# A change to a kernel

A Trainium2 kernel in raw Bass. Each change is traced through the code before it is run; then its result is given, and at the end why.

## The inputs

From the reference program:

~~~python
kernel_name = 'mk_gnn_preln_d2_gnn_r8_1de512'
~~~

The reference program's inputs, by name, type and shape:

~~~text
x: float32 [6250, 64]
src: int32 [200000]
dst: int32 [200000]
edge_type_32: int32 [200000]
edge_weight: float32 [200000]
L0_gnn_weight: float32 [4, 64, 64]
L0_gnn_w_comp: float32 [32, 4]
L0_gnn_bias: float32 [64]
L1_gnn_W1_l: float32 [64, 32]
L1_gnn_b1: float32 [32]
L1_gnn_W1_r: float32 [64, 32]
L1_gnn_W2_l: float32 [32, 64]
L1_gnn_b2: float32 [64]
L1_gnn_W2_r: float32 [32, 64]
~~~

## The kernel

This version passes the check below. Parts that the changes do not touch are left out, as marked.

~~~python
from contextlib import ExitStack
import concourse.bass as bass
from concourse import mybir
def gnn_kernel(nc, x, src, dst, etype, weight_e, w_basis, w_comp, bias,
               w1_l, b1, w1_r, w2_l, b2, w2_r, out):
    f32, bf16, i32, u32 = mybir.dt.float32, mybir.dt.bfloat16, mybir.dt.int32, mybir.dt.uint32
    f16, f8 = mybir.dt.float16, mybir.dt.float8e4
    ALU, ACT, AX = mybir.AluOpType, mybir.ActivationFunctionType, mybir.AxisListType.X
    P = 128
    N, D = x.shape
    E = src.shape[0]
    NB, NR = w_basis.shape[0], w_comp.shape[0]
    HID = w1_l.shape[1]
    EPS = 1e-5
    TPG = 4
    WIN = 24
    U = 8
    SUB = 128
    BLK = -(-E // (P * SUB))
    FULL_T = E // SUB
    REST = E - FULL_T * SUB
    GROUPS = -(-(-(-E // SUB)) // (TPG * U)) * U
    STEPS = GROUPS // U
    GB = P // TPG
    GALL = BLK * GB
    TALL = BLK * P
    NBLK = -(-N // P)
    NREST = N - (NBLK - 1) * P
    ACCW = NBLK * P + WIN
    XMAX = -(-N // WIN)
    XN = N // P
    XREST = N - XN * P
    KEYS_AFTER = 2
    XH = (XN + 2) // 2
    ST = U * TPG
    PAD = 1_000_000
    WD = 8
    WCOL = WD * NBLK
    WVIS = 3
    WPS = 2 * U
    NW = WPS * STEPS
    WP, WC = 112, NW // 112
    HW = WPS // 2
    HDST = HW * WD
    HALVES = 2 * STEPS
    EXACT = 16
    CH = 8
    FULLC = HALVES // CH
    RESTH = HALVES - FULLC * CH
    NBUF = 3
    TRIPS = FULLC // NBUF
    H3W = 3 * HID + 1
    HROW = 112
    assert XN + 1 == NBLK and 0 < XREST < P and NR * TPG == P and D == 64 and WP * WC == NW and NW * WD == NBLK * P
    assert CH * HDST == 512 and TRIPS * NBUF == FULLC and RESTH > 0
    tables = [nc.dram_tensor(f"table{k}", (N, D), f32).ap() for k in range(3)]
    meta_dram = nc.dram_tensor("meta_dram", (2, GALL), i32).ap()
    tiles_dram = nc.dram_tensor("tiles_dram", (2, TALL), f32).ap()
    keys_dram = nc.dram_tensor("keys_dram", (TALL, SUB * 2), f32).ap()
    start_dram = nc.dram_tensor("start_dram", (NW,), i32).ap()
    types_dram = nc.dram_tensor("types_dram", ((STEPS + 2) * ST * SUB,), i32).ap()
    early_dram = nc.dram_tensor("early_dram", (HALVES + 4, HROW, HDST), f32).ap()
    a_dram = nc.dram_tensor("a_dram", (HALVES + 3, P, NBLK * HDST // 2), bf16).ap()
    with ExitStack() as ctx:
        def sb(name, shape, dt):
            return ctx.enter_context(nc.sbuf_tensor(name, shape, dt))
        def sem(name):
            return ctx.enter_context(nc.semaphore(name))
        a_words = CH * NBLK * HDST // 4
        arena_rows = sb("arena_rows", [P, a_words], f32)
        def in_arena(arena, n, dt):
            return arena[:, n * TALL:(n + 1) * TALL].bitcast(dt)
        dst_rows, src_rows, wgt_rows = (in_arena(arena_rows, n, dt).rearrange("p (b e) -> p b e", e=SUB)
                                        for n, dt in enumerate((i32, i32, f32)))
        edge_rows_f = sb("edge_rows_f", [P, 2, BLK, SUB], f32)
        dst_rows_f, src_rows_f = edge_rows_f[:, 0, :, :], edge_rows_f[:, 1, :, :]
        arena_cols = sb("arena_cols", [P, a_words], f32)
        dst_rel, src_cols, wgt_cols = (in_arena(arena_cols, n, f32) for n in range(3))
        arena_coef = sb("arena_coef", [P, (STEPS + 1) * ST * NB], f32)
        low_high = sb("low_high", [P, 3, 16], f32)
        low_high_t = sb("low_high_t", [BLK, 2, GB], f32)
        meta_t = sb("meta_t", [BLK, 2, GB], i32)
        tables_i = sb("tables_i", [33, 2 * GALL], i32)
        meta = tables_i[0:1, :].rearrange("p (k g) -> p k g", k=2)
        starts = tables_i[32:33, 0:NW]
        shift = sb("shift", [P, XMAX], f32)
        types = sb("types", [P, U * SUB], i32)
        types_hot = sb("types_hot", [P, U * SUB], bf16)
        no_type = sb("no_type", [64, ((STEPS + 2) * ST * SUB - E) // 64], i32)
        thr_i = sb("thr_i", [P, WC], i32)
        thr = sb("thr", [P, 3, WC], f32)
        tile_cnt = sb("tile_cnt", [P, WC], f32)
        tile_cnt_i = sb("tile_cnt_i", [P, WC], i32)
        edge_cnt = sb("edge_cnt", [P, WC], f32)
        start_i = sb("start_i", [P, WC], i32)
        arena_win = sb("arena_win", [P, NW + WVIS * (P + WCOL) + WCOL // 2], f32)
        win_used = [0]
        def in_arena_win(n, dt):
            win_used[0] += n
            return arena_win[:, win_used[0] - n:win_used[0]].bitcast(dt)
        wbase = in_arena_win(NW, f32)
        iota_l = sb("iota_l", [P, P], f16)
        iota_q = sb("iota_q", [P, WCOL], f16)
        keys = sb("keys", [P, WPS, WVIS, 2], f32)
        key_rel = sb("key_rel", [P, 2, 2, WVIS], f32)
        row_hot = in_arena_win(WVIS * P, bf16).rearrange("p (j v c) -> p j v c", j=2, v=WVIS)
        col_hot = in_arena_win(WVIS * WCOL, bf16).rearrange("p (j v c) -> p j v c", j=2, v=WVIS)
        above = in_arena_win(WCOL // 2, bf16)
        a_half = edge_rows_f[:, :, :, :].rearrange("p a b e -> p (a b e)")[:, 0:NBLK * HDST // 2].bitcast(f8).rearrange(
            "p (h b d) -> p h b d", h=2, b=NBLK)
        above_sum = sb("above_sum", [P, NW], f32)
        base_bc = above_sum[:, 0:GALL].bitcast(i32)
        neg_exact = sb("neg_exact", [P, 1], f32)
        faults = sb("faults", [P, 8], f32)
        fault_i = sb("fault_i", [1, 1], i32)
        ones = sb("ones", [P, 1], f32)
        from_parts = sb("from_parts", [H3W, HID + 1], f32)
        rel_i = sb("rel_i", [P, 1], i32)
        rel_of_p = sb("rel_of_p", [P, 1], f32)
        comp_f = sb("comp_f", [P, TPG * NB], f32)
        comp_r = sb("comp_r", [P, TPG * NB], f32)
        comp_parts = sb("comp_parts", [P, 3, TPG * NB], bf16)
        ident = sb("ident", [P, P], f32)
        iota_i = sb("iota_i", [P, WIN], i32)
        iota = sb("iota", [P, WIN], f32)
        idx = sb("idx", [P, U, TPG], i32)
        rows = sb("rows", [P, U, TPG, D], f32)
        hot = sb("hot", [P, 2, TPG, WIN], f32)
        wts = sb("wts", [P, 2, TPG, NB, WIN], f32)
        x_rel = sb("x_rel", [P, TPG], f32)
        x_hot = sb("x_hot", [P, TPG, WIN], f32)
        x_wts = sb("x_wts", [P, TPG, NB, WIN], f32)
        acc = sb("acc", [P, 2, ACCW], f32)
        keys_all = arena_coef[:, 0:2 * TALL].rearrange("p (b e k) -> p b e k", e=SUB, k=2)
        scratch = arena_coef[:, 2 * TALL:3 * TALL]
        wbase_i = arena_coef[:, 3 * TALL:3 * TALL + NW].bitcast(i32)
        iota_w_i = arena_coef[:, 3 * TALL + NW:3 * TALL + NW + WCOL].bitcast(i32)
        iota_l_i = arena_coef[:, 3 * TALL + NW + WCOL:3 * TALL + NW + WCOL + P].bitcast(i32)
        tile_high = arena_win[:, NW:NW + TALL]
        shift_i = arena_rows[:, a_words - XMAX:a_words].bitcast(i32)
        rows_flat = rows[:, :, :, :].rearrange("p u t d -> p (u t d)")
        blk_of_i = arena_cols[:, 0:TALL].bitcast(i32)
        tiles_t = rows_flat[0:BLK, 0:2 * P].rearrange("p (k t) -> p k t", k=2)
        key_rows = arena_rows[0:WP, 0:WC * SUB * 2].rearrange("p (c f) -> p c f", f=SUB * 2)
        norm_mid = arena_rows[:, 0:NBLK * D].rearrange("p (j d) -> p j d", d=D)
        xb = arena_rows[:, 0:NBLK * D].rearrange("p (b d) -> p b d", d=D)
        PW = (NBLK * H3W + 1) // 2
        parts1 = arena_rows[:, NBLK * D:NBLK * D + PW].bitcast(bf16)[:, 0:NBLK * H3W].rearrange(
            "p (b c) -> p b c", c=H3W)
        sums_st = acc[:, 1, 0:NBUF * 512].rearrange("p (n c) -> p n c", n=NBUF)
        hid_t = acc[0:HID, 1, NBUF * 512:(NBUF + 1) * 512]
        hid_at = (NBUF + 1) * 512
        hid_c, rest_c = (acc[:, 1, hid_at + n * 4 * HID:hid_at + (n + 1) * 4 * HID].rearrange(
            "p (q c) -> p q c", c=HID) for n in range(2))
        parts_at = hid_at + 8 * HID
        early_ld = acc[:, 1, parts_at + PW:parts_at + PW + NBUF * 512].rearrange("p (n c) -> p n c", n=NBUF)
        parts2 = acc[:, 1, parts_at:parts_at + PW].bitcast(bf16)[:, 0:NBLK * H3W].rearrange(
            "p (b c) -> p b c", c=H3W)
        node_rows_a = sb("node_rows_a", [P, XN + 2, D], f32)
        xa = node_rows_a[:, 0:NBLK, :]
        g_rows = node_rows_a[:, 0:NBLK, :]
        NT = FULL_T + 1
        tile_rows = node_rows_a[0:1, :, :].rearrange("p j d -> p (j d)")[:, 0:2 * NT].rearrange(
            "p (k t) -> p k t", k=2)
        xc = sb("xc", [P, NBLK, D], f32)
        right1 = xc[:, 0:NBLK, 0:HID]
        centred = edge_rows_f[:, :, :, :].rearrange("p a b e -> p (a b e)")[:, 0:NBLK * D].rearrange(
            "p (b d) -> p b d", d=D)
        blk_used = [NBLK * HDST // 2]
        def in_edge_rows(n):
            blk_used[0] += n
            assert blk_used[0] <= 2 * BLK * SUB
            return edge_rows_f[:, :, :, :].rearrange("p a b e -> p (a b e)")[:, blk_used[0] - n:blk_used[0]]
        blk_x = in_edge_rows(2 * D).rearrange("p (j d) -> p j d", j=2)
        blk_sum = in_edge_rows(4 * P).rearrange("p (j h n) -> p j h n", j=2, h=2)
        blk_rows = in_edge_rows(2 * D).rearrange("p (j d) -> p j d", j=2)
        blk_sq = in_edge_rows(D)
        blk_t = in_edge_rows(2 * P)[0:D, :].rearrange("p (j n) -> p j n", j=2)
        blk_g = in_edge_rows(2 * (HID + 1)).rearrange("p (j d) -> p j d", j=2)
        early_st = in_edge_rows(2 * HDST).rearrange("p (h d) -> p h d", h=2)
        blk_stat = sb("blk_stat", [P, 2, 4], f32)
        eps = sb("eps", [P, 1], f32)
        nodes_i = sb("nodes_i", [1, STEPS - 2], i32)
        stat = sb("stat", [P, 4, NBLK], f32)
        recip_cnt = sb("recip_cnt", [P, NBLK], f32)
        basis_sb = sb("basis_sb", [P, 2, D], f32)
        w1_sb = sb("w1_sb", [D, 2 * HID], f32)
        w2l_sb = sb("w2l_sb", [H3W, D], f32)
        w2r_sb = sb("w2r_sb", [HID, D], f32)
        bias_bc = sb("bias_bc", [P, D], f32)
        b1_bc = sb("b1_bc", [P, HID], f32)
        b2_bc = sb("b2_bc", [P, D], f32)
        ps = ctx.enter_context(nc.psum_tensor("ps", [P, 8, 512], f32))
        blk_banks = [(ps[:, 6, :], ps[:, 7, :]), (ps[:, 0, :], ps[:, 1, :])]
        early_ps = ps[0:H3W, 7, 0:HDST]
        coef = ps[:, 2, ST * NB:2 * ST * NB].rearrange("p (t b) -> p t b", b=NB)
        s_pad = sem("s_pad")
        s_dst = sem("s_dst")
        s_src = sem("s_src")
        s_wgt = sem("s_wgt")
        s_xa = sem("s_xa")
        mid_ready = sem("mid_ready")
        squared = sem("squared")
        s_comp = sem("s_comp")
        s_consts = sem("s_consts")
        types_stored = sem("types_stored")
        types_loaded = sem("types_loaded")
        pool_consts = sem("pool_consts")
        dve_step = sem("dve_step")
        from_parts_step = sem("from_parts_step")
        rows_cast = sem("rows_cast")
        keys_ready = sem("keys_ready")
        keys_stored = sem("keys_stored")
        low_high_ready = sem("low_high_ready")
        low_high_tr = sem("low_high_tr")
        tiles_ready = sem("tiles_ready")
        tiles_stored = sem("tiles_stored")
        tile_high_back = sem("tile_high_back")
        tile_rows_back = sem("tile_rows_back")
        meta_ready = sem("meta_ready")
        meta_stored = sem("meta_stored")
        meta_back = sem("meta_back")
        thr_ready = sem("thr_ready")
        tile_signs = sem("tile_signs")
        tile_cnt_ready = sem("tile_cnt_ready")
        key_rows_in = sem("key_rows_in")
        starts_ready = sem("starts_ready")
        starts_stored = sem("starts_stored")
        starts_back = sem("starts_back")
        tr_done = sem("tr_done")
        dst_copied = sem("dst_copied")
        cols_copied = sem("cols_copied")
        comp_ready = sem("comp_ready")
        types_hot_ready = sem("types_hot_ready")
        coef_mm = sem("coef_mm")
        coef_done = sem("coef_done")
        var_ready = sem("var_ready")
        std_ready = sem("std_ready")
        table_rows_ready = sem("table_rows_ready")
        table_stored = sem("table_stored")
        idx_ready = sem("idx_ready")
        idx_ready_sage = sem("idx_ready_sage")
        gathers_begun = sem("gathers_begun")
        gathered = [sem(f"gathered{u}") for u in range(U)]
        onehot_ready = sem("onehot_ready")
        wts_ready = sem("wts_ready")
        mm_done = sem("mm_done")
        psum_free = sem("psum_free")
        stand_in = sem("stand_in")
        x_step = sem("x_step")
        x_wts_ready = sem("x_wts_ready")
        x_mm_done = sem("x_mm_done")
        sums_ready = sem("sums_ready")
# ... lines 254 to 302 left out
        def node_rows(dram, first, last):
            return dram[first * P:last * P, :].rearrange("(b p) d -> p b d", p=P)
# ... lines 305 to 307 left out
        POOL_CONSTS = 18
        def late_from(c):
            return max(4 * c - 2, 0)
        CONST_DMAS = 16 * (NB + 6 + 3)
        @block.sync
        def _(sp):
# ... lines 314 to 327 left out
            sp.wait_ge(pool_consts, POOL_CONSTS)
            sp.dma_start(types_dram[E:(STEPS + 2) * ST * SUB].rearrange("(a b) -> a b", a=64),
                         no_type[:, :]).then_inc(types_stored, 16)
            def load_types(first_tile):
                rows_t = types_dram[bass.ds(first_tile * SUB, ST * SUB)].rearrange(
                    "(a g t e) -> a t g e", a=1, t=TPG, e=SUB)
                for t in range(TPG):
                    sp.dma_start(types[t * NR:(t + 1) * NR, :].rearrange("p (g e) -> p g e", e=SUB),
                                 rows_t[:, t, :, :].to_broadcast([NR, U, SUB])).then_inc(types_loaded, 16)
# ... lines 337 to 358 left out
            sp.wait_ge(types_hot_ready, 1)
            load_types(ST)
            for h in range(2):
                sp.dma_start(a_dram[HALVES + 1 + h, :, :],
# ... lines 363 to 372 left out
            def load_keys(it, s):
                sp.wait_ge(hots_ready, it * WPS + (s + 1))
                first = sp.snap(regs[s], min_val=0, max_val=FULL_T * SUB + SUB)
                sp.dma_start(keys[:, s, :, :],
                             keys_flat[bass.ds(first * 2, P * WVIS * 2)].rearrange("(p v k) -> p v k", v=WVIS, k=2)
                             ).then_inc(keys_loaded[s], 16)
            def store_half(index, h):
                sp.dma_start(a_dram[bass.ds(index, 1), :, :].rearrange("a p n -> p (a n)"),
                             a_half[:, h, :, :].rearrange("p b d -> p (b d)").bitcast(bf16)).then_inc(a_stored[h], 16)
            def store_early(index, h):
                sp.dma_start(early_dram[bass.ds(index, 1), :, :].rearrange("a p n -> p (a n)"),
                             early_st[0:HROW, h, :]).then_inc(early_stored[h], 16)
            with sp.Fori(0, STEPS) as it:
# ... lines 386 to 394 left out
                sp.wait_ge(types_hot_ready, it + 2)
                load_types((it + 2) * ST)
                sp.wait_ge(win_read, it * WPS + (HW + 2))
                store_half(it * 2 + 1, 0)
# ... lines 399 to 408 left out
            def load_matrix(chunk, buf, halves=CH, first=0):
                src_cols_ = slice(first * HDST // 2, NBLK * HDST // 2)
                sp.dma_start(a_buf[buf][:, 0:halves, :].bitcast(bf16)[:, :, src_cols_],
                             a_dram[bass.ds(chunk * CH + 1, halves), :, src_cols_].rearrange("h p n -> p h n")
                             ).then_inc(a_loaded[buf], 16)
# ... lines 414 to 450 left out
        def _(pool):
# ... lines 452 to 460 left out
            pool.iota(wbase_i[:, :], [[WCOL, NW]], base=0, channel_multiplier=0).then_inc(pool_consts, 1)
            pool.iota(iota_l_i[:, :], [[1, P]], base=0, channel_multiplier=0).then_inc(pool_consts, 1)
            pool.iota(iota_w_i[:, :], [[1, NBLK], [NBLK, WD]], base=0, channel_multiplier=0).then_inc(pool_consts, 1)
            pool.memset(ident[:, :], 0.0).then_inc(pool_consts, 1)
# ... lines 465 to 479 left out
            def gather_group(k, ready, it, u):
                pool.wait_ge(ready, it * U + (GROUPS * max(k - 1, 0) + u + 1))
                pool.wait_ge(mm_done, it * U + (GROUPS * k + u + 1))
                pool.sem_inc(gathers_begun, 1)
                for t in range(TPG):
                    pool.indirect_dma_start(
                        rows[:, u, t, :], None, tables[k],
                        bass.IndirectOffsetOnAxis(ap=idx[:, u, t:t + 1].bitcast(u32), axis=0),
                    ).then_inc(gathered[u], 16)
            def gathers(k, ready):
                with pool.Fori(0, STEPS) as it:
                    for u in range(U):
                        gather_group(k, ready, it, u)
# ... lines 493 to 496 left out
            for c in range(WC):
                pool.indirect_dma_start(
                    key_rows[:, c, :], None, keys_dram,
                    bass.IndirectOffsetOnAxis(ap=tile_cnt_i[0:WP, c:c + 1].bitcast(u32), axis=0),
                ).then_inc(key_rows_in, 16)
# ... lines 502 to 514 left out
        def _(act):
# ... lines 516 to 518 left out
            for t in range(TPG):
                act.dma_start(comp_f[t * NR:(t + 1) * NR, t * NB:(t + 1) * NB], w_comp).then_inc(s_comp, 16)
            for b in range(NB):
                act.dma_start(basis_sb[(b // 2) * D:(b // 2 + 1) * D, b % 2, :], w_basis[b, :, :]).then_inc(s_consts, 16)
            act.dma_start(w1_sb[:, 0:HID], w1_l).then_inc(s_consts, 16)
# ... lines 524 to 534 left out
            def copy_cols(n):
                tile = src_cols if n < 4 else wgt_cols
                q, w = (n % 4) * 512, min(512, TALL - (n % 4) * 512)
                act.wait_ge(tr_done, n + 1)
                act.activation(tile[:, q:q + w], ps[:, n % 6, 0:w], ACT.Copy).then_inc(cols_copied, 1)
# ... lines 540 to 542 left out
            def copy_idx(tile0, u, ready):
                act.activation(idx[:, u, :], src_cols[:, bass.ds(tile0, TPG)], ACT.Copy).then_inc(ready, 1)
# ... lines 545 to 569 left out
            def copy_early(n, it, h):
                act.wait_ge(early_mm, n + 2)
                act.wait_ge(early_stored[h], it * 16 + (16 if h else 32))
                act.sem_inc(copies_begun, 1)
                act.activation(early_st[0:H3W, h, :], early_ps, ACT.Copy).then_inc(early_read, 1)
            def blk_deviation(i, j, b):
                st = blk_stat[:, j, :]
                act.wait_ge(blk_x_ready, i + 1)
                act.sem_inc(copies_begun, 1)
                act.activation(blk_sq[:, :], xb[:, b, :].rearrange("p a d -> p (a d)"), ACT.Copy, scale=-1.0 / D,
                               accum_out=st[:, 0:1]).then_inc(blk_act, 1)
                act.wait_ge(blk_act, i * 2 + 1)
                act.sem_inc(copies_begun, 1)
                act.activation(blk_sq[:, :], xb[:, b, :].rearrange("p a d -> p (a d)"), ACT.Square, bias=st[:, 0:1],
                               accum_out=st[:, 1:2]).then_inc(blk_act, 1)
                act.wait_ge(blk_act, i * 2 + 2)
                act.activation(st[:, 2:3], st[:, 1:2], ACT.Sqrt, bias=eps[:, 0:1], scale=1.0 / D).then_inc(blk_std, 1)
            def blk_transposed(i, j):
                act.wait_ge(blk_tr, i + 1)
                act.activation(blk_t[:, j, :], blk_banks[j][1][0:D, 0:P], ACT.Copy).then_inc(blk_t_ready, 1)
# ... lines 590 to 593 left out
            with act.Fori(0, STEPS) as it:
                for u in range(U):
# ... lines 596 to 619 left out
                    act.wait_ge(mm_done, it * U + (U + u + 1))
                    copy_idx((it + 1) * ST + u * TPG, u, idx_ready)
                act.reg_mov(blk, blk_next)
                act.reg_mov(blk_next, it)
# ... lines 624 to 629 left out
            def copy_sums(n, bank, stage, wide):
                act.wait_ge(conv_mm, n)
                act.activation(sums_st[0:H3W, stage, 0:wide], ps[0:H3W, bank, 0:wide], ACT.Copy).then_inc(conv_read, 1)
            def copy_hidden(n, wide):
                act.wait_ge(hid_tr, n)
                act.activation(hid_t[:, 0:wide], ps[0:HID, 5, 0:wide], ACT.Copy).then_inc(hid_t_ready, 1)
# ... lines 636 to 654 left out
            with act.Else():
                act.wait_ge(var_ready, 2)
                act.activation(stat[:, 3, 0:NBLK], stat[:, 2, 0:NBLK], ACT.Sqrt).then_inc(std_ready, 1)
                for k in (1, 2):
# ... lines 659 to 661 left out
                    with act.Fori(0, STEPS) as it:
                        for u in range(U):
                            act.wait_ge(mm_done, it * U + (GROUPS * k + u + 1))
                            copy_idx(it * ST + u * TPG, u, idx_ready_sage)
                act.wait_ge(table_rows_ready, 4)
                act.dma_start(node_rows(out, 0, NBLK - 1), g_rows[:, 0:NBLK - 1, :]).then_inc(s_out, 16)
# ... lines 668 to 671 left out
        def _(dve):
            def chain(step, base=0):
                done = [0]
                def link(ins):
                    done[0] += 1
                    ins.then_inc(step, 1)
                    dve.wait_ge(step, base + done[0])
                return link
# ... lines 680 to 689 left out
            def norm(rows_in, mid, res, p, n, waits, link):
                st = stat[0:p, :, 0:n]
                link(dve.tensor_reduce(st[:, 0, :], rows_in, axis=AX, op=ALU.add))
                link(dve.tensor_scalar(st[:, 0, :], st[:, 0, :], 1.0 / D, None, ALU.mult))
                mean = st[:, 0, :].unsqueeze(2).to_broadcast([p, n, D])
                link(dve.tensor_tensor(mid, rows_in, mean, ALU.subtract))
# ... lines 696 to 711 left out
            link(dve.tensor_reduce(low_high[:, 2, BLK - 1:BLK], fill_off, axis=AX, op=ALU.max))
            dve.nop().then_inc(low_high_ready, 1)
            dve.wait_ge(s_src, 48)
            blk_of = blk_of_i.rearrange("p (b e) -> p b e", e=SUB)
            dve.tensor_copy(src_rows_f, src_rows)
            link(dve.tensor_single_scalar(blk_of, src_rows, 7, ALU.logical_shift_right))
            dve.nop().then_inc(rows_cast, 1)
            dve.wait_ge(pool_consts, POOL_CONSTS)
            link(dve.tensor_copy(thr[:, 0, :], thr_i[:, :]))
            dve.tensor_scalar(thr[:, 1, :], thr[:, 0, :], float(NBLK), None, ALU.mult)
            link(dve.tensor_scalar(thr[:, 2, :], thr[:, 0, :], -0.5, None, ALU.add))
            dve.nop().then_inc(thr_ready, 1)
            dve.wait_ge(s_xa, 32)
            st = stat[:, :, 0:NBLK]
            halves = [slice(0, XH), slice(XH, NBLK)]
            link(dve.tensor_reduce(st[:, 0, :], xa, axis=AX, op=ALU.add))
            link(dve.tensor_scalar(st[:, 0, :], st[:, 0, :], 1.0 / D, None, ALU.mult))
            for js in halves:
                mean = st[:, 0, js].unsqueeze(2).to_broadcast([P, js.stop - js.start, D])
                dve.tensor_tensor(norm_mid[:, js, :], xa[:, js, :], mean, ALU.subtract).then_inc(mid_ready, 1)
            dve.wait_ge(low_high_tr, 1)
            tr = ps[0:BLK, 6, 0:3 * P].rearrange("b (k n) -> b k n", k=3)
            link(dve.tensor_copy(tiles_t[:, :, :], tr[:, 0:2, :]))
            dve.nop().then_inc(tiles_ready, 1)
            dve.scalar_tensor_tensor(out=keys_all[:, :, :, 0], in0=dst_rows_f, scalar=float(NBLK), in1=blk_of,
                                     op0=ALU.mult, op1=ALU.add)
            link(dve.scalar_tensor_tensor(out=keys_all[:, :, :, 1], in0=blk_of, scalar=-float(P), in1=src_rows_f,
                                          op0=ALU.mult, op1=ALU.add))
            dve.nop().then_inc(keys_ready, 1)
            for h, js in enumerate(halves):
                dve.wait_ge(squared, h + 1)
                link(dve.tensor_reduce(st[:, 1, js], xc[:, js, :], axis=AX, op=ALU.add))
            dve.tensor_scalar(st[:, 2, :], st[:, 1, :], 1.0 / D, EPS, ALU.mult, ALU.add).then_inc(var_ready, 1)
            dve.wait_ge(std_ready, 1)
            link(dve.reciprocal(st[:, 1, :], st[:, 3, :]))
            scale = st[:, 1, :].unsqueeze(2).to_broadcast([P, NBLK, D])
            dve.wait_ge(mid_ready, 2)
            link(dve.scalar_tensor_tensor(out=xc[:, 0:NBLK, :], in0=norm_mid, scalar=0.0, in1=scale,
                                          op0=ALU.max, op1=ALU.mult))
            dve.nop().then_inc(table_rows_ready, 1)
            by_group = tr.rearrange("b k (g t) -> b k g t", t=TPG)
            dve.tensor_reduce(low_high_t[:, 0, :], by_group[:, 0, :, :], axis=AX, op=ALU.min)
            link(dve.tensor_reduce(low_high_t[:, 1, :], by_group[:, 2, :, :], axis=AX, op=ALU.max))
            link(dve.tensor_scalar(low_high_t[:, 0, :], low_high_t[:, 0, :], float(N - 1), None, ALU.min))
            link(dve.tensor_tensor(low_high_t[:, 1, :], low_high_t[:, 1, :], low_high_t[:, 0, :], ALU.subtract))
            link(dve.tensor_scalar(low_high_t[:, 1, :], low_high_t[:, 1, :], 0.0, -(WIN - 1) / 2, ALU.max, ALU.add))
            link(dve.tensor_scalar(low_high_t[:, 1, :], low_high_t[:, 1, :], 1.0 / WIN, None, ALU.mult))
            link(dve.tensor_copy(meta_t[:, :, :], low_high_t[:, :, :]))
            dve.nop().then_inc(meta_ready, 1)
            dve.wait_ge(tile_signs, WC)
            link(dve.tensor_scalar(tile_cnt[:, :], tile_cnt[:, :], 0.5, TALL / 2, ALU.mult, ALU.add))
            link(dve.tensor_copy(tile_cnt_i[:, :], tile_cnt[:, :]))
            dve.nop().then_inc(tile_cnt_ready, 1)
            dve.tensor_copy(iota[:, :], iota_i[:, :])
            dve.tensor_copy(shift[:, :], shift_i[:, :])
            dve.tensor_copy(wbase[:, :], wbase_i[:, :])
            dve.tensor_copy(iota_l[:, :], iota_l_i[:, :])
            dve.tensor_copy(iota_q[:, :], iota_w_i[:, :])
            link(dve.tensor_single_scalar(rel_i[:, :], rel_i[:, :], NR - 1, ALU.bitwise_and))
            link(dve.tensor_copy(rel_of_p[:, :], rel_i[:, :]))
            for n in range(4):
                q, w = n * 512, min(512, TALL - n * 512)
                dve.wait_ge(tr_done, n + 9)
                dve.tensor_copy(dst_rel[:, q:q + w], ps[:, (n + 8) % 6, 0:w]).then_inc(dst_copied, 1)
            dve.wait_ge(dst_copied, 4)
            def count_below(into, a, b, bound, tmp):
                link(dve.tensor_tensor(tmp, a, b, ALU.subtract))
                link(dve.tensor_scalar(tmp, tmp, bound, None, ALU.is_lt, ALU.add, accum_out=into))
            tmp = scratch[:, 0:BLK * (SUB - 1)].rearrange("p (b e) -> p b e", b=BLK)
            count_below(faults[:, 0:1], dst_rows_f[:, :, 1:SUB], dst_rows_f[:, :, 0:SUB - 1], 0.0, tmp)
            dve.wait_ge(tile_rows_back, 16)
            count_below(faults[0:1, 2:3], tile_rows[:, 0, 1:NT], tile_rows[:, 1, 0:NT - 1], 0.0, scratch[0:1, 0:NT - 1])
            dve.wait_ge(meta_back, 32)
            groups_of = dst_rel.rearrange("p (g t) -> p g t", t=TPG)
            link(dve.tensor_tensor(groups_of, groups_of,
                                   base_bc[:, :].unsqueeze(2).to_broadcast([P, GALL, TPG]), ALU.subtract))
            dve.wait_ge(pool_consts, POOL_CONSTS)
            count_below(faults[0:1, 5:6], meta[0:1, 0, 2 * U - 1:(STEPS - 1) * U:U], nodes_i[:, :], 0.0,
                        scratch[0:1, 0:STEPS - 2])
            dve.memset(a_half[:, 1, :, :].rearrange("p b d -> p (b d)").bitcast(bf16), 0.0)
            link(dve.memset(blk_x[:, :, :], 0.0))
            dve.nop().then_inc(blk_zeroed, 1)
            dve.memset(blk_g[:, :, HID:HID + 1], 1.0)
            dve.wait_ge(s_comp, 16 * TPG)
            link(dve.tensor_copy(comp_parts[:, 0, :], comp_f[:, :]))
            link(dve.tensor_tensor(comp_r[:, :], comp_f[:, :], comp_parts[:, 0, :], ALU.subtract))
            link(dve.tensor_copy(comp_parts[:, 1, :], comp_r[:, :]))
            link(dve.tensor_tensor(comp_r[:, :], comp_r[:, :], comp_parts[:, 1, :], ALU.subtract))
            link(dve.tensor_copy(comp_parts[:, 2, :], comp_r[:, :]))
            dve.nop().then_inc(comp_ready, 1)
            dve.wait_ge(key_rows_in, 16 * WC)
            for c in range(WC):
                link(dve.tensor_scalar(scratch[0:WP, 0:SUB], key_rows[:, c, 0:2 * SUB:2], thr[0:WP, 1, c:c + 1], None,
                                       ALU.is_lt, ALU.add, accum_out=edge_cnt[0:WP, c:c + 1]))
            link(dve.scalar_tensor_tensor(out=edge_cnt[0:WP, :], in0=tile_cnt[0:WP, :], scalar=float(SUB),
                                          in1=edge_cnt[0:WP, :], op0=ALU.mult, op1=ALU.add))
            link(dve.tensor_copy(start_i[0:WP, :], edge_cnt[0:WP, :]))
            dve.nop().then_inc(starts_ready, 1)
            dve.wait_ge(starts_back, 16)
            lens = scratch[32:33, 0:NW - 1]
            link(dve.tensor_tensor(lens, starts[:, 1:NW], starts[:, 0:NW - 1], ALU.subtract))
            link(dve.tensor_scalar(lens, lens, float(P * WVIS), None, ALU.is_gt, ALU.add, accum_out=faults[32:33, 3:4]))
            link(dve.tensor_scalar(faults[32:33, 4:5], starts[:, NW - 1:NW], float(E - P * WVIS), None, ALU.is_lt))
            dve.wait_ge(keys_stored, 16)
            dve.wait_ge(table_stored, 32)
            dve.wait_ge(parts_ready, 1)
            dve.wait_ge(s_consts, CONST_DMAS)
            def types_to_hot(n_expr):
                dve.wait_ge(types_loaded, n_expr * (16 * TPG))
                dve.tensor_scalar(types_hot[:, :], types[:, :], rel_of_p[:, 0:1], None,
                                  ALU.is_equal).then_inc(types_hot_ready, 1)
            def coefficients(n_expr, tile0):
                dve.wait_ge(coef_mm, n_expr)
                dve.tensor_tensor(coef,
                                  ps[:, 5, 0:ST * NB].rearrange("p (t b) -> p t b", b=NB),
                                  wgt_cols[:, bass.ds(tile0, ST)].unsqueeze(2).to_broadcast([P, ST, NB]),
                                  ALU.mult).then_inc(coef_done, 1)
            dve.wait_ge(cols_copied, 8)
            types_to_hot(1)
            coefficients(1, 0)
            iota_w = iota[:, :].unsqueeze(1).to_broadcast([P, TPG, WIN])
            def weigh(into, hots, cf):
                return dve.tensor_tensor(into, hots.unsqueeze(2).to_broadcast([P, TPG, NB, WIN]),
                                         cf.unsqueeze(3).to_broadcast([P, TPG, NB, WIN]), ALU.mult)
            x_done = dve.alloc_register("dve_x_done")
            x_steps = dve.alloc_register("dve_x_steps")
# ... lines 838 to 842 left out
            def window_keys(it, u):
                for j in range(2):
                    dve.wait_ge(keys_loaded[2 * u + j], it * 16 + 16)
                dve.tensor_tensor(key_rel[:, u % 2, :, :], keys[:, 2 * u:2 * u + 2, :, 0],
                                  wbase[:, bass.ds(it * WPS + 2 * u, 2)].unsqueeze(2).to_broadcast([P, 2, WVIS]),
                                  ALU.subtract).then_inc(key_rel_ready, 1)
            BLK_STEPS = 7
            def blk_sums(i, j, b, added):
                dve.wait_ge(psum_free, added)
                dve.tensor_copy(blk_sum[:, j, :, :], acc[:, :, b]).then_inc(blk_summed, 1)
            def blk_done(i, j, n):
                return n if j else i * BLK_STEPS + n
            def blk_layer(n, i, j, b):
                if n == 0:
                    dve.wait_ge(blk_mm, i + 1)
                    dve.tensor_tensor(blk_rows[:, j, :], blk_banks[j][0][:, 0:D], bias_bc[:, :],
                                      ALU.add).then_inc(blk_step[j], 1)
                else:
                    dve.wait_ge(x_loaded[j], 16 if j else i * 16 + 16)
                    dve.wait_ge(blk_step[j], blk_done(i, j, 1))
                    dve.scalar_tensor_tensor(out=xb[:, b, :].rearrange("p a d -> p (a d)"), in0=blk_rows[:, j, :],
                                             scalar=0.0, in1=blk_x[:, j, :], op0=ALU.max, op1=ALU.add
                                             ).then_inc(blk_x_ready, 1)
            def blk_norm(i, j, b):
                st = blk_stat[:, j, :]
                dve.wait_ge(blk_std, i + 1)
                dve.reciprocal(st[:, 3:4], st[:, 2:3]).then_inc(blk_step[j], 1)
                dve.tensor_scalar(blk_rows[:, j, :], xb[:, b, :].rearrange("p a d -> p (a d)"), st[:, 0:1], 0.0,
                                  ALU.add, ALU.max).then_inc(blk_normed, 1)
            def blk_split(n, i, j, b):
                rstd, g = blk_stat[:, j, 3:4], blk_g[:, j, 0:HID]
                hi_one, mid_, lo = (parts1[:, b, a:z].rearrange("p a c -> p (a c)")
                                    for a, z in ((0, HID + 1), (HID + 1, 2 * HID + 1), (2 * HID + 1, H3W)))
                left, right = (blk_banks[j][0][:, D + q * HID:D + (q + 1) * HID] for q in range(2))
                if n == 0:
                    dve.wait_ge(blk_w1_mm, i + 1)
                    if j == 0:
                        dve.wait_ge(parts_ready, i + 1)
                dve.wait_ge(blk_step[j], blk_done(i, j, 2 + n))
                if n == 0:
                    dve.scalar_tensor_tensor(out=right1[:, b, :].rearrange("p a c -> p (a c)"), in0=right,
                                             scalar=rstd, in1=b1_bc[:, :], op0=ALU.mult, op1=ALU.add)
                    ins = dve.tensor_scalar(g, left, rstd, None, ALU.mult)
                elif n == 1:
                    ins = dve.tensor_copy(hi_one, blk_g[:, j, :])
                elif n == 2:
                    ins = dve.tensor_tensor(g, g, hi_one[:, 0:HID], ALU.subtract)
                elif n == 3:
                    ins = dve.tensor_copy(mid_, g)
                elif n == 4:
                    ins = dve.tensor_tensor(g, g, mid_, ALU.subtract)
                else:
                    ins = dve.tensor_copy(lo, g)
                ins.then_inc(blk_step[j] if n < 5 else parts_ready, 1)
            blk = dve.alloc_register("dve_blk")
            blk_next = dve.alloc_register("dve_blk_next")
            dve.reg_mov(blk, 0)
            dve.reg_mov(blk_next, 0)
            def window_hots(it, u, j):
                b = bass.ds(dve.snap(blk, min_val=0, max_val=NBLK - 2), 1)
                dve.wait_ge(win_mm, it * WPS + (2 * u + j + 1))
                for v in range(WVIS):
                    dve.tensor_scalar(row_hot[:, j, v, :], iota_l[:, :], keys[:, 2 * u + j, v, 1:2], None,
                                      ALU.is_equal)
                    if (j, v) == (0, 0):
                        dve.wait_ge(key_rel_ready, it * U + (u + 1))
                    if (u, j) == (1, 1) and v < 2:
                        blk_layer(v, it, 0, b)
                    if (u, j, v) == (3, 1, 1):
                        blk_norm(it, 0, b)
                    if (u, j) == (6, 1):
                        blk_split(v, it, 0, b)
                    if (u, j) == (7, 0):
                        blk_split(3 + v, it, 0, b)
                    ins = dve.tensor_scalar(col_hot[:, j, v, :], iota_q[:, :], key_rel[:, u % 2, j, v:v + 1], None,
                                            ALU.is_equal)
                ins.then_inc(hots_ready, 1)
            def aggregate(k):
                parts, nb = (P, 2) if k == 0 else (D, 1)
                dve.reg_mov(prev, 0)
                dve.memset(ps[:, 1, 0:2 * WIN], 0.0).then_inc(stand_in, 1)
                dve.wait_ge(stand_in, k + 1)
                if k == 0:
                    dve.sem_inc(psum_free, 1)
                def add_sums(slot, base, i_expr):
                    into = acc[0:parts, 0:nb, bass.ds(base, WIN)]
                    dve.wait_ge(mm_done, i_expr + (GROUPS * k + U))
                    dve.wait_ge(psum_free, i_expr + (GROUPS + 1) * k + 1)
                    dve.tensor_tensor(into, into, ps[0:parts, slot, 0:nb * WIN].rearrange("p (b w) -> p b w", w=WIN),
                                      ALU.add).then_inc(psum_free, 1)
                with dve.Fori(0, STEPS) as it:
                    dve.load(regs[0:U], meta[0:1, 0, bass.ds(it * U, U)])
                    dve.load(regs[U:2 * U], meta[0:1, 1, bass.ds(it * U, U)])
                    for u in range(U):
                        i = it * U + u
                        tile0 = it * (U * TPG) + u * TPG
                        extra = dve.snap(regs[U + u], min_val=0, max_val=XMAX - 1)
                        if k == 0 and u == 0:
                            types_to_hot(it + 2)
                        if k == 0 and u == 0:
                            b = dve.snap(blk, min_val=0, max_val=NBLK - 2)
                            blk_sums(it, 0, bass.ds(b * P, P), i + 1)
                        if k == 0:
                            window_keys(it, u)
                        rel = dst_rel[:, bass.ds(tile0, TPG)]
                        cf = coef[:, u * TPG:(u + 1) * TPG, :]
                        if k == 0 and u == 0:
                            dve.wait_ge(coef_done, it + 1)
                        dve.tensor_tensor(hot[:, u % 2, :, :], iota_w, rel.unsqueeze(2).to_broadcast([P, TPG, WIN]),
                                          ALU.is_equal).then_inc(onehot_ready if k == 0 else wts_ready, 1)
                        with dve.If(extra > 0):
                            dve.reg_mov(x_base, regs[u])
                            with dve.Fori(0, extra) as j:
                                dve.tensor_scalar(x_rel[:, :], rel, shift[:, bass.ds(j, 1)], None,
                                                  ALU.add).then_inc(x_step, 1)
                                dve.wait_ge(x_step, dve.snap(x_steps) + 1)
                                ins = dve.tensor_tensor(x_hot[:, :, :], iota_w,
                                                        x_rel[:, :].unsqueeze(2).to_broadcast([P, TPG, WIN]),
                                                        ALU.is_equal)
# ... lines 962 to 983 left out
                        if k == 0 and u == U - 1:
                            dve.wait_ge(wts_ready, i + 1)
                            coefficients(it + 2, (it + 1) * ST)
                        if k == 0 and u == 0:
                            dve.wait_ge(blk_summed, it + 1)
# ... lines 989 to 1013 left out
            def banks(width, p=P):
                return ps[0:p, 0:-(-NBLK // 8), :].rearrange("p k (b d) -> p (k b) d", d=D)[:, 0:NBLK, 0:width]
            def per_node(v, w):
                return v.unsqueeze(2).to_broadcast([P, NBLK, w])
            def per_feature(v, w):
                return v.unsqueeze(1).to_broadcast([P, NBLK, w])
            def transposed(n, p, into):
                for q in range(-(-NBLK // 4)):
                    w = min(4, NBLK - 4 * q) * P
                    dve.wait_ge(node_mm, n + q + 1)
                    dve.tensor_copy(into[:, q * 512:q * 512 + w], ps[0:p, q % 8, 0:w]).then_inc(ps_read, 1)
            NQ = -(-NBLK // 4)
            xb_v, g_v, xc_v = xb[:, :, :], g_rows, xc[:, 0:NBLK, :]
            def general():
# ... lines 1028 to 1046 left out
                dve.wait_ge(node_mm, 3 + NQ)
                link(dve.tensor_scalar(recip_cnt[:, :].unsqueeze(2), banks(HID + 1)[:, :, HID:HID + 1], 1.0, None,
                                       ALU.max))
                link(dve.reciprocal(recip_cnt[:, :], recip_cnt[:, :]))
                hid = g_v[:, :, 0:HID]
                link(dve.tensor_tensor(hid, banks(HID), per_node(recip_cnt[:, :], HID), ALU.mult))
                link(dve.tensor_tensor(hid, hid, right1, ALU.add))
                link(dve.tensor_scalar(hid, hid, 0.0, None, ALU.max))
                dve.nop().then_inc(table_rows_ready, 1)
                dve.nop().then_inc(node_in, 1)
# ... lines 1057 to 1068 left out
            CHUNK_STEPS = 11
            def hidden(c, blk0, w):
# ... lines 1071 to 1075 left out
                dve.wait_ge(sums_mm, c + 1)
                link(dve.tensor_scalar(rc.unsqueeze(2), sums[:, :, HID:HID + 1], 1.0, None, ALU.max))
                dve.sem_inc(recip_begun, 1)
                link(dve.reciprocal(rc, rc))
                link(dve.tensor_tensor(hid, sums[:, :, 0:HID], rc.unsqueeze(2).to_broadcast([P, w, HID]), ALU.mult))
                link(dve.tensor_tensor(hid, hid, right1[:, bass.ds(blk0, w), :], ALU.add))
                dve.tensor_scalar(hid, hid, 0.0, None, ALU.max).then_inc(hid_ready, 1)
                dve.wait_ge(hid_ready, c + 1)
                link(dve.tensor_copy(hi, hid))
# ... lines 1085 to 1092 left out
            def output(e, blk0, w):
                res = g_rows[:, bass.ds(blk0, w), :]
                dve.wait_ge(out_mm, e + 1)
                dve.tensor_tensor(res, ps[:, 4, 0:w * D].rearrange("p (q c) -> p q c", c=D),
                                  recip_cnt[:, bass.ds(blk0, w)].unsqueeze(2).to_broadcast([P, w, D]),
                                  ALU.mult).then_inc(out_step, 1)
                dve.wait_ge(out_step, e + 1)
                dve.tensor_tensor(res, res, xb[:, bass.ds(blk0, w), :], ALU.add).then_inc(out_ready, 1)
            def dense():
                dve.memset(parts2[:, :, HID:HID + 1], 1.0).then_inc(parts2_ready, 1)
                hidden(0, NBLK - 1, 1)
                with dve.Fori(0, TRIPS) as it:
                    for n in range(NBUF):
                        hidden(it * NBUF + (n + 1), it * (-NBUF * 4) + (FULLC - 1 - n) * 4, 4)
                with dve.Fori(0, TRIPS) as it:
                    for n in range(NBUF):
                        output(it * NBUF + n, it * (NBUF * 4) + n * 4, 4)
                output(FULLC, NBLK - 1, 1)
            aggregate(0)
            dve.wait_ge(faults_mm, 1)
            link(dve.tensor_scalar(faults[0:1, 6:7], ps[0:1, 2, 0:1], 1.0, None, ALU.min))
            link(dve.tensor_copy(fault_i[:, :], faults[0:1, 6:7]))
            dve.nop().then_inc(fault_known, 1)
# ... lines 1116 to 1122 left out
        def _(pe):
# ... lines 1124 to 1143 left out
            def type_rows(n_expr, done_before):
                pe.wait_ge(types_hot_ready, n_expr)
                if done_before is not None:
                    pe.wait_ge(coef_done, done_before)
                for g in range(U):
                    for part in range(3):
                        ins = pe.matmul(ps[:, 5, g * TPG * NB:(g + 1) * TPG * NB],
                                        types_hot[:, g * SUB:(g + 1) * SUB], comp_parts[:, part, :],
                                        start=part == 0, stop=part == 2)
                ins.then_inc(coef_mm, 1)
            def window(it, u, j):
                pe.wait_ge(hots_ready, it * WPS + (WPS + 2 * u + j + 1))
                pe.wait_ge(win_read, it * WPS + (2 * u + j + 1))
                for v in range(WVIS):
                    ins = pe.matmul(ps[:, 3 + j, 0:WCOL], row_hot[:, j, v, :], col_hot[:, j, v, :],
                                    start=v == 0, stop=v == WVIS - 1)
                ins.then_inc(win_mm, 1)
            pe.wait_ge(comp_ready, 1)
            type_rows(1, None)
            x_seen = pe.alloc_register("pe_x_seen")
            pe.reg_mov(x_seen, 0)
            regs = [pe.alloc_register(f"pe_extra{n}") for n in range(U)]
            def products(slot, hots, weights, k, u):
                for t in range(TPG):
                    if k:
                        ins = pe.matmul(ps[0:D, slot, 0:WIN], rows[:, u, t, :], hots[:, t, :],
                                        start=t == 0, stop=t == TPG - 1)
                        continue
                    for half in range(2):
                        ins = pe.matmul(ps[half * D:(half + 1) * D, slot, 0:2 * WIN], rows[:, u, t, :],
                                        weights[:, t, 2 * half:2 * half + 2, :].rearrange("p b w -> p (b w)"),
                                        start=t == 0, stop=t == TPG - 1)
                return ins
            def blk_products(i, j):
                pe.wait_ge(blk_summed, i + 1)
                for h in range(2):
                    ins = pe.matmul(blk_banks[j][0][:, 0:D], blk_sum[:, j, h, :], basis_sb[:, h, :],
                                    start=h == 0, stop=h == 1)
                ins.then_inc(blk_mm, 1)
            def blk_transpose(i, j, read=2 * STEPS + 1):
                if j == 0:
                    pe.wait_ge(early_read, read)
                pe.wait_ge(blk_normed, i + 1)
                pe.sem_inc(pe_waited, 1)
                pe.transpose(blk_banks[j][1][0:D, 0:P], blk_rows[:, j, :], ident[:, :]).then_inc(blk_tr, 1)
            def blk_times_w1(i, j):
                pe.wait_ge(blk_t_ready, i + 1)
                pe.matmul(blk_banks[j][0][:, D:2 * D], blk_t[:, j, :], w1_sb[:, :],
                          start=True, stop=True).then_inc(blk_w1_mm, 1)
            def early_sums(n, h, second):
                if not second:
                    pe.wait_ge(early_read, n + 1)
                    pe.sem_inc(pe_waited, 1)
                for b in range(NBLK // 2, NBLK) if second else range(NBLK // 2):
                    ins = pe.matmul(early_ps, parts1[:, b, :], a_half[:, h, b, :],
                                    start=b == 0, stop=b == NBLK - 1)
                if second:
                    ins.then_inc(early_mm, 1)
# ... lines 1202 to 1240 left out
            def from_sums(wide, rhs):
                for b in range(NBLK):
                    for h in range(len(rhs)):
                        k_rows = rhs[h].shape[0]
                        ins = pe.matmul(ps[:, b // 8, (b % 8) * D:(b % 8) * D + wide],
                                        acc[0:k_rows, h, b * P:(b + 1) * P], rhs[h],
                                        start=h == 0, stop=h == len(rhs) - 1)
                ins.then_inc(node_mm, 1)
            def transposes(tile, wide, read_before):
                for b in range(NBLK):
                    if b % 4 == 0 and b // 4 >= 8:
                        pe.wait_ge(ps_read, read_before + b // 4 - 7)
                    ins = pe.transpose(ps[0:wide, b // 4 % 8, (b % 4) * P:(b % 4 + 1) * P], tile[:, b, 0:wide],
                                       ident[:, :])
                    if b % 4 == 3 or b == NBLK - 1:
                        ins.then_inc(node_mm, 1)
            def from_transposed(p, rhs):
                for b in range(NBLK):
                    ins = pe.matmul(ps[:, b // 8, (b % 8) * D:(b % 8 + 1) * D], acc[0:p, 1, b * P:(b + 1) * P], rhs,
                                    start=True, stop=True)
                ins.then_inc(node_mm, 1)
            def dense_begins(n):
                pe.wait_ge(conv_read, n)
                pe.sem_inc(pe_waited, 1)
            def dense(buf, bank, blocks, lo, hi, parts):
                for q in range(lo, hi):
                    b, halves = blocks[q]
                    ins = pe.matmul(ps[0:H3W, bank, 0:halves * HDST], parts[:, b, :],
                                    a_buf[buf][:, 0:halves, b * HDST:(b + 1) * HDST],
                                    start=q == 0, stop=q == len(blocks) - 1)
                if hi == len(blocks):
                    ins.then_inc(conv_mm, 1)
            def times(done, stage, w, weights, wide, early=None):
                for q in range(w):
                    cols = slice(q * P, (q + 1) * P)
                    ins = pe.matmul(ps[:, 4, q * D:q * D + wide], sums_st[0:H3W, stage, cols], weights,
                                    start=True, stop=early is None)
                    if early is not None:
                        ins = pe.matmul(ps[:, 4, q * D:q * D + wide], early_ld[0:H3W, early, cols], weights,
                                        start=False, stop=True)
                ins.then_inc(done, 1)
            def sums_hidden(e):
                pe.wait_ge(conv_read, e + (NBUF + 1))
                early = e % NBUF if 0 < e < FULLC else None
                if early is not None:
                    pe.wait_ge(early_loaded[early], 16 * ((e - 1) // NBUF + 1))
                times(sums_mm, (e - 1) % NBUF if e else 0, 4 if e else 1, from_parts[:, :], HID + 1, early)
            def transpose_hidden(e):
                pe.wait_ge(hid_ready, e + 1)
                for q in range(4 if e else 1):
                    ins = pe.transpose(ps[0:HID, 5, q * P:(q + 1) * P], hid_c[:, q, :], ident[:, :])
                ins.then_inc(hid_tr, 1)
            def times_w2r(e):
                pe.wait_ge(hid_t_ready, e + 1)
                for q in range(4 if e else 1):
                    ins = pe.matmul(ps[:, 6, q * D:(q + 1) * D], hid_t[:, q * P:(q + 1) * P], w2r_sb[:, :],
                                    start=True, stop=True)
                ins.then_inc(root_mm, 1)
            def sums_out(f, stage, w):
                pe.wait_ge(conv_read, f + (NBUF + FULLC + 2))
                if not (isinstance(f, int) and f == 0):
                    pe.wait_ge(out_ready, f)
                times(out_mm, stage, w, w2l_sb[:, :], D)
# ... lines 1304 to 1361 left out
            NQ = -(-NBLK // 4)
# ... lines 1363 to 1395 left out
_INS = ['x', 'src', 'dst', 'edge_type_32', 'edge_weight', 'L0_gnn_weight', 'L0_gnn_w_comp', 'L0_gnn_bias',
        'L1_gnn_W1_l', 'L1_gnn_b1', 'L1_gnn_W1_r', 'L1_gnn_W2_l', 'L1_gnn_b2', 'L1_gnn_W2_r']
def kernel(**inputs):
# ... lines 1399 to 1404 left out
    for name in _INS:
        a = _np.ascontiguousarray(inputs[name])
        arrays[f"in_{name}"] = a
        args.append(nc.dram_tensor(f"in_{name}", a.shape, _mybir.dt.from_np(a.dtype), kind="ExternalInput").ap())
    args.append(nc.dram_tensor("out_0", tuple(inputs['x'].shape), _mybir.dt.float32, kind="ExternalOutput").ap())
# ... lines 1410 to 1413 left out
~~~

## The check

Each version is built for the chip and then run in the instruction-level simulator with its race detector on. The run must end, and the outputs must be finite and agree with the reference within bounds. A version can fail by a data race, a semaphore race, a deadlock, NaN or inf, wrong values, a read of memory that it has not written, or a refusal by the build. The simulator fills memory that was never written with NaN and refuses most reads of bytes that still belong to an earlier tile. The race detector takes semaphore waits and drains, with what follows from them, as order. Queue order serves between TensorE's matmuls and transposes, except in the row-tile case below; on another engine it does not order a compute instruction's write after an earlier compute instruction's read, whatever the distance. It also counts as data races, when nothing orders them, two engines on one PSUM bank and 32-partition quadrant, reads included; two matmuls from different row tiles of one tiling mode into one bank and quadrant; and two Pool instructions in which different Q7 cores both read or both write the same 16 partitions, the cores being counted from each operand's start partition. A wait on an engine's compute instruction covers its earlier compute instructions. Most reads of SBUF or PSUM bytes last written under another tensor's name are refused, padding included.

## Change 1, to the kernel above

~~~diff
--- before.py
+++ after.py
@@ -99,7 +99,6 @@
             win_used[0] += n
             return arena_win[:, win_used[0] - n:win_used[0]].bitcast(dt)
         wbase = in_arena_win(NW, f32)
-        iota_l = sb("iota_l", [P, P], f16)
         iota_q = sb("iota_q", [P, WCOL], f16)
         keys = sb("keys", [P, WPS, WVIS, 2], f32)
         key_rel = sb("key_rel", [P, 2, 2, WVIS], f32)
@@ -194,6 +193,7 @@
         blk_banks = [(ps[:, 6, :], ps[:, 7, :]), (ps[:, 0, :], ps[:, 1, :])]
         early_ps = ps[0:H3W, 7, 0:HDST]
         coef = ps[:, 2, ST * NB:2 * ST * NB].rearrange("p (t b) -> p t b", b=NB)
+        iota_l = ps[:, 2, 2 * ST * NB:2 * ST * NB + P]
         s_pad = sem("s_pad")
         s_dst = sem("s_dst")
         s_src = sem("s_src")
@@ -765,7 +765,6 @@
             dve.tensor_copy(iota[:, :], iota_i[:, :])
             dve.tensor_copy(shift[:, :], shift_i[:, :])
             dve.tensor_copy(wbase[:, :], wbase_i[:, :])
-            dve.tensor_copy(iota_l[:, :], iota_l_i[:, :])
             dve.tensor_copy(iota_q[:, :], iota_w_i[:, :])
             link(dve.tensor_single_scalar(rel_i[:, :], rel_i[:, :], NR - 1, ALU.bitwise_and))
             link(dve.tensor_copy(rel_of_p[:, :], rel_i[:, :]))
@@ -774,6 +773,7 @@
                 dve.wait_ge(tr_done, n + 9)
                 dve.tensor_copy(dst_rel[:, q:q + w], ps[:, (n + 8) % 6, 0:w]).then_inc(dst_copied, 1)
             dve.wait_ge(dst_copied, 4)
+            dve.tensor_copy(iota_l, iota_l_i[:, :])
             def count_below(into, a, b, bound, tmp):
                 link(dve.tensor_tensor(tmp, a, b, ALU.subtract))
                 link(dve.tensor_scalar(tmp, tmp, bound, None, ALU.is_lt, ALU.add, accum_out=into))
@@ -902,7 +902,7 @@
                 b = bass.ds(dve.snap(blk, min_val=0, max_val=NBLK - 2), 1)
                 dve.wait_ge(win_mm, it * WPS + (2 * u + j + 1))
                 for v in range(WVIS):
-                    dve.tensor_scalar(row_hot[:, j, v, :], iota_l[:, :], keys[:, 2 * u + j, v, 1:2], None,
+                    dve.tensor_scalar(row_hot[:, j, v, :], iota_l, keys[:, 2 * u + j, v, 1:2], None,
                                       ALU.is_equal)
                     if (j, v) == (0, 0):
                         dve.wait_ge(key_rel_ready, it * U + (u + 1))
~~~

### Trace

1. The diff, hunk by hunk.
 - The SBUF tensor `iota_l` ([P, P], f16) goes.
 - `iota_l` becomes an f32 view of `ps`, bank 2, columns `2*ST*NB` to `2*ST*NB+P`.
 - The copy `iota_l_i` to `iota_l` before `rel_i` goes.
 - The copy is issued after `dve.wait_ge(dst_copied, 4)`.
 - `window_hots` reads the PSUM view as in0 of `tensor_scalar`. No semaphore or count changes.

2. Shapes. `ST = 32`. `basis_sb` and the four bases in `products` give NB = 4, so ST*NB = 128. `coef` is columns 128:256 and `iota_l` is 256:384, inside 512 and disjoint. SBUF shrinks by 256 bytes per partition.

3. Are the operands legal? The copy reads i32 in SBUF and writes f32 in PSUM, a 4-byte write, which the Trainium skill on PSUM allows VectorE. `tensor_scalar` has one PSUM tensor input, a pointer scalar `keys[...]` in SBUF (f32) and bf16 output in SBUF. The rule of at most one PSUM tensor input holds. Values 0..127 are exact in f32, as they were in f16, so `is_equal` gives the same result.

4. Is the source intact at the later read? `iota_l_i` is `arena_coef` from 3*TALL+NW+WCOL. The asserts fit STEPS = NBLK = 49, hence NW = 784, WCOL = 392, and TALL = 1664 fits: columns 6168:6296 of 6400. `keys_all` ends at 3328 and `scratch` spans 3328:4992. Pool wrote the range before `POOL_CONSTS`, on which DVE has waited. A later matrix buffer over this arena needs `a_dram` halves that the window loop makes, far after. The copy is also followed by `link` waits, which cover it. The source stands.

5. Does a transpose overwrite the new columns? Transposes go to bank n % 6, n = 0..11. Bank 2 gets n = 2 (read by ACT) and n = 8, 512 wide, over columns 256:384. DVE reads n = 8 first, then waits `tr_done` up to 12 and `dst_copied` 4. At the old place, before that read, the write would have collided or been lost. At the new place transposes 8 to 11 are complete and their reads awaited. ACT's read of n = 2 must precede transpose 8 for the passing data to be right, so order reaches DVE through `tr_done`.

6. Is the write visible to its first read on DVE? Queue order alone would not serve. `count_below` follows at once with two `link` calls; each waits on an instruction issued after the copy, covering it. The first `window_hots` is much later. Ordered.

7. Who writes bank 2 during the first pass? Windows use banks 3 and 4 (`3 + j`), type rows bank 5, block work banks 6, 7 and later 0, 1, early sums bank 7, and the stand-in bank 1. `coefficients` writes 128:256 of bank 2 from DVE. At it = 0, a middle it = 24 and it = 48 the range 256:384 receives no printed write.

8. Could extra products or slots sit in bank 2? The slot choice is in left-out lines of `aggregate` and of PE's first pass. A product is at most 2*WIN = 48 columns wide; at column 0, as `products` writes, it reaches neither `coef` nor `iota_l`. `start=True` clears bits, not data, and no matmul accumulates on `iota_l`. The collision rule is by bank and quadrant, though: a PE write unordered with a `window_hots` read would be a race. In the extra branch DVE has to await `x_mm_done` before it can add the result, and the window reads lie outside that loop body. The exact lines are not shown.

9. Faults matmul: `ps[0:1, 2, 0:1]`. The last reads of `iota_l` are in the final `window_hots`, u = 7, j = 1. Its third `col_hot` raises `hots_ready`, and the last PE `window` waits for 48*16 + 16 + 14 + 1 + 1 = 800, so all row comparisons are complete before that window. A faults matmul after the window loop is ordered. Its position is left out; nothing printed puts it earlier.

10. Do later uses matter? `general` and the SAGE part reuse bank 2 after `aggregate(0)`, when `iota_l` is no longer read. PE's earliest such write also follows the awaited windows on its own queue.

11. Weighing: the riskiest new access is the `window_hots` read of bank 2 against PE writes to that bank, for extra groups and faults. It closes by `pe.wait_ge(hots_ready, it * WPS + (WPS + 2 * u + j + 1))` for what follows the windows, while the extra products rest on partly hidden lines. The start is closed by `dve.wait_ge(dst_copied, 4)`. The forecast is a pass, with a PSUM bank race as the remaining possibility.

Verdict before the run: it passes the check (chance of passing: 82 in 100).

### Result

The version passed the check.

## Why change 1 passed

A near version failed with a data race:

~~~text
PsumBankConflict: PSUM bank conflict (core 0): DVE WRITE(ps) and the earlier PE WRITE(ps) both use PSUM bank 2, partitions 0-31, and nothing orders them: the earlier instruction is PE instruction #33 and engine DVE is only synchronized with PE instructions through #29.
Prior Instruction I-4777 :  PE Matmult out=[dt.float32@ps_set+1408:[[4096, 128], [1, 128]]] in=[dt.float32@ident_set:[[128, 128], [1, 128]], dt.float32@edge_rows_f_set+384:[[3328, 128], [1, 128]]] start_tensor_calc=True stop_tensor_calc=True is_transpose=True tile_size=(128, 128) tile_position=(0, 0)  update:S[tr_done]++1
[cut]
~~~

From that version to this one:

~~~diff
--- before.py
+++ after.py
@@ -766,5 +766,4 @@
             dve.tensor_copy(shift[:, :], shift_i[:, :])
             dve.tensor_copy(wbase[:, :], wbase_i[:, :])
-            dve.tensor_copy(iota_l[:, :], iota_l_i[:, :])
             dve.tensor_copy(iota_q[:, :], iota_w_i[:, :])
             link(dve.tensor_single_scalar(rel_i[:, :], rel_i[:, :], NR - 1, ALU.bitwise_and))
@@ -775,4 +774,5 @@
                 dve.tensor_copy(dst_rel[:, q:q + w], ps[:, (n + 8) % 6, 0:w]).then_inc(dst_copied, 1)
             dve.wait_ge(dst_copied, 4)
+            dve.tensor_copy(iota_l, iota_l_i[:, :])
             def count_below(into, a, b, bound, tmp):
                 link(dve.tensor_tensor(tmp, a, b, ALU.subtract))
@@ -903,5 +903,5 @@
                 dve.wait_ge(win_mm, it * WPS + (2 * u + j + 1))
                 for v in range(WVIS):
-                    dve.tensor_scalar(row_hot[:, j, v, :], iota_l[:, :], keys[:, 2 * u + j, v, 1:2], None,
+                    dve.tensor_scalar(row_hot[:, j, v, :], iota_l, keys[:, 2 * u + j, v, 1:2], None,
                                       ALU.is_equal)
                     if (j, v) == (0, 0):
~~~

The easiest place to break is the first write of `iota_l`, now in bank 2, columns 256:384. The setup transposes pass through `ps[:, (n + 8) % 6, 0:w]`, and the one for n = 0 fills all 512 columns of that bank. The new copy stands after `dve.wait_ge(tr_done, n + 9)` has run up to 12 and after `dve.wait_ge(dst_copied, 4)`. PE's setup transposes, and DVE's own reads of them, are therefore finished.

The near version kept the copy before that loop. Its message names a DVE write and PE #33, a transpose at `ps_set+1408`. 1408 = 2*512 + 384, so this is bank 2, columns 384:512. The input `edge_rows_f_set+384` is block 3 of the destination rows. It is the last quarter of the transpose that the first `dst_rel` copy awaits, and DVE was synchronized only through #29.

The columns do not overlap 256:384. The deciding rule, stated by the message and by the Trainium skill's PSUM page, goes by bank and 32-partition quadrant, not by address. In the kernel before change 1 the copy at the old place wrote SBUF, so no bank was involved.

During the loop the printed lines put only DVE's `coef` in bank 2. The slots of the extra products are not printed.

The trace in hindsight. The forecast was right. Step 5 decided it: it placed the bank 2 transpose (n = 8), the wait up to `tr_done` 12 and the collision at the old place, which the near run confirms.

The recount agrees: row length 3328 gives BLK 13 and TALL 1664; the source spans 6168:6296 of 6400; the final `hots_ready` wait is 768 + 16 + 14 + 1 + 1 = 800.

Steps 8, 9 and 10 rested on left-out lines (product slots, place of the faults matmul, later bank 2 writes), and step 4 guessed at the later arena buffer. Step 5 inferred ACT's order from the passing kernel. The pass settles these doubts for the checker only, and only on the paths that this run took; a chip was not run.

To carry over. When a constant moves from SBUF into spare columns of a PSUM bank, list every earlier use of that whole bank, setup transposes included, and check that the first write is ordered, by waits or drains, after those of other engines in the same quadrant; against them disjoint columns do not help.
